# A change to a kernel

A Trainium2 kernel in Tile. Each change is traced through the code before it is run; then its result is given, and at the end why.

## The inputs

From the reference program:

~~~python
kernel_name = 'mk_conv_preact_d2_conv_nhwc512_b660c7'
def setup_inputs(seed: int = 0):
    np.random.seed(seed)
    _w = jnp.asarray
    def _rec_inputs():
        import jax
        import jax.numpy as jnp
        _gk = jax.random.key(seed)
        x = -0.0002928 + 1 * jax.random.normal(jax.random.fold_in(_gk, 1), (8, 32, 32, 512), jnp.float32)
        return x
    x = _rec_inputs()
    def _L0_conv_setup():
        import jax, jax.numpy as jnp
        import numpy as np
        DIM = 512
        HEAD_DIM = 32
        NUM_HEADS = DIM // HEAD_DIM
        SCALE = HEAD_DIM ** (-0.5)
        key = jax.random.key(seed)
        k1, k2, k3 = jax.random.split(key, 3)
        B, H, W, C = (8, 32, 32, DIM)
        x = jax.random.normal(k1, (B, H, W, C), dtype=jnp.float32)
        w_qkv = jax.random.normal(k2, (C, 3 * C), dtype=jnp.float32) * C ** (-0.5)
        w_proj = jax.random.normal(k3, (C, C), dtype=jnp.float32) * C ** (-0.5)
        b_proj = jnp.zeros((C,), dtype=jnp.float32)
        return {'x': x, 'w_qkv': w_qkv, 'w_proj': w_proj, 'b_proj': b_proj}
    _L0_conv_all = _L0_conv_setup()
    _L0_conv_in = {k: v for k, v in _L0_conv_all.items() if k in ('w_qkv', 'w_proj', 'b_proj', )}
    del _L0_conv_all
    def _L1_conv_setup():
        import jax, jax.numpy as jnp
        import numpy as np
        NUM_HEADS = 4
        KEY_DIM = 128
        def rel_to_abs(rel):
            B, heads, L, ww, dim = rel.shape
            flat = rel.reshape(B, heads, L, ww * (2 * ww - 1))[:, :, :, ww - 1:-1]
            return flat.reshape(B, heads, L, ww, 2 * (ww - 1))[..., :ww]
        def relative_logits(pos_q, pos_emb_w, pos_emb_h):
            q_w = jnp.transpose(pos_q, (0, 3, 1, 2, 4))
            rel_w = jnp.einsum('bhxyd,dr->bhxyr', q_w, pos_emb_w)
            rel_w = rel_to_abs(rel_w)
            q_h = jnp.transpose(pos_q, (0, 3, 2, 1, 4))
            rel_h = jnp.einsum('bhyxd,dr->bhyxr', q_h, pos_emb_h)
            rel_h = rel_to_abs(rel_h)
            rel_h = jnp.transpose(rel_h, (0, 1, 3, 2, 4))
            return rel_w[:, :, :, :, None, :] + rel_h[:, :, :, :, :, None]
        key = jax.random.key(seed)
        ks = jax.random.split(key, 7)
        B, H, W, C = (8, 32, 32, 512)
        emb = NUM_HEADS * KEY_DIM
        stddev = KEY_DIM ** (-0.5)
        return {'x': jax.random.normal(ks[0], (B, H, W, C), jnp.float32), 'Wq': jax.random.normal(ks[1], (C, emb), jnp.float32) * 0.02, 'Wk': jax.random.normal(ks[2], (C, emb), jnp.float32) * 0.02, 'Wv': jax.random.normal(ks[3], (C, emb), jnp.float32) * 0.02, 'Wo': jax.random.normal(ks[4], (emb, emb), jnp.float32) * 0.02, 'pos_emb_w': jax.random.normal(ks[5], (KEY_DIM, 2 * W - 1), jnp.float32) * stddev, 'pos_emb_h': jax.random.normal(ks[6], (KEY_DIM, 2 * H - 1), jnp.float32) * stddev}
    _L1_conv_all = _L1_conv_setup()
    _L1_conv_in = {k: v for k, v in _L1_conv_all.items() if k in ('Wq', 'Wk', 'Wv', 'Wo', 'pos_emb_w', 'pos_emb_h', )}
    del _L1_conv_all
    return {
        "x": x,
        "L0_conv_w_qkv": _L0_conv_in["w_qkv"],
        "L0_conv_w_proj": _L0_conv_in["w_proj"],
        "L0_conv_b_proj": _L0_conv_in["b_proj"],
        "L1_conv_Wq": _L1_conv_in["Wq"],
        "L1_conv_Wk": _L1_conv_in["Wk"],
        "L1_conv_Wv": _L1_conv_in["Wv"],
        "L1_conv_Wo": _L1_conv_in["Wo"],
        "L1_conv_pos_emb_w": _L1_conv_in["pos_emb_w"],
        "L1_conv_pos_emb_h": _L1_conv_in["pos_emb_h"],
    }
~~~

## The kernel

This version passes the check below. Parts that the changes do not touch are left out, as marked.

~~~python
import math
from contextlib import ExitStack, nullcontext
import concourse.bass as bass
import concourse.tile as tile
from concourse import mybir
from concourse.masks import make_identity
from concourse._compat import with_exitstack
F32 = mybir.dt.float32
BF16 = mybir.dt.bfloat16
I32 = mybir.dt.int32
AF = mybir.ActivationFunctionType
ALU = mybir.AluOpType
AX = mybir.AxisListType
PSUM = bass.MemoryType.PSUM
P = 128
# ... lines 16 to 18 left out
BLOCKS = 8
# ... lines 20 to 35 left out
):
    nc = tc.nc
    B, IH, IW, C = x.shape
    N = IH * IW
    CC = C // P
    NT = N // P
    NB = 512
    NH = N // NB
    D0 = 32
    H1, D1 = 4, 128
    HB = P // D0
    xf = x.rearrange("b h w c -> b (h w) c")
    of = out.rearrange("b h w c -> b (h w) c")
    consts = ctx.enter_context(tc.tile_pool(name="consts", bufs=1))
    mem = ctx.enter_context(tc.tile_pool(name="mem", bufs=1))
    small = ctx.enter_context(tc.tile_pool(name="small", bufs=1))
    psum = ctx.enter_context(tc.tile_pool(name="psum", bufs=1, space=PSUM))
    dram = ctx.enter_context(
        tc.tile_pool(name="scratch", bufs=1, space=bass.MemoryType.DRAM)
# ... lines 55 to 63 left out
    def wide_tile(name, shape=None):
        return wide[0][1].tile(shape or [P, NB // P, NB], F32, tag="ps", name=name, bufs=1)
    open_wide()
    def block(name, shape=None, dtype=F32):
        return mem.tile(shape or [P, CC, N], dtype, tag="block", name=name, bufs=BLOCKS)
    def chunks(block):
        return [block[:, i, :] for i in range(CC)]
    def bank(name, shape=None):
        return psum.tile(shape or [P, NB], F32, tag="bank", name=name, bufs=3)
# ... lines 73 to 95 left out
    mvs = [consts.tile([P, 32], F32, tag=f"mv{i}", name=f"mv{i}") for i in range(2)]
    for t in mvs:
        nc.gpsimd.memset(t, 0.0)
    n_checks = B * (CC + H1) * NH
# ... lines 100 to 102 left out
    HC, HN = CC // 2, NB // 2
# ... lines 104 to 106 left out
    class Matrix:
# ... lines 108 to 114 left out
        def add_up(self, engines, store, keep=False):
# ... lines 116 to 121 left out
            ):
                engine = engines[i]
                with tc.issue_after(last_form[0].ins) if engine is nc.vector else nullcontext():
# ... lines 125 to 139 left out
    ORDER = [0, 5, 1, 4, 6, 2, 3]
    FIRST_TWO, LAST_FIVE, LAST_ALONE = [0, 1], [5, 4, 6, 2, 3], [5, 6, 4, 3, 2]
    class Stream:
        def __init__(self, plan):
# ... lines 144 to 149 left out
            for _ in ORDER:
                self.ahead()
        def load(self, n, i):
            with tc.issue_after(self.behind.ins) if self.behind is not None else nullcontext():
                self.fetch(n, i)
        def fetch(self, n, i):
# ... lines 156 to 165 left out
            elif rows:
                for c in range(HC):
                    t = mem.tile([P, HN], F32, tag="w", name=f"w_{m.name}_{n}_{i}_{c}", bufs=16)
                    nc.sync.dma_start(t, src[:, c, :])
                    got.append(t)
            else:
                t = mem.tile([P, HC, P], F32, tag="w", name=f"w_{m.name}_{n}_{i}", bufs=16)
# ... lines 173 to 178 left out
        def take(self, i):
            got = self.tiles.pop((self.at, i)) if self.plan[self.at][2] else self.tiles[self.at, i]
            return got
        def ahead(self):
# ... lines 183 to 186 left out
            if use is not None:
                self.load(*use)
        def hold(self):
            self.held = True
            return
            yield
        def release(self):
            if self.waiting:
                self.waiting -= 1
                self.held = False
                self.ahead()
                self.held = self.waiting > 0
    put = [None]
    def put_away(xT, name):
        kept = []
        for cc in range(len(xT)):
            d = dram.tile([P, N], F32, tag="kept", name=f"d_{name}_{cc}", bufs=4 * CC)
            put[0] = nc.sync.dma_start(d, xT[cc])
            kept.append(d)
        return kept
    def fetch(kept, x):
        xT = chunks(x)
        for cc in range(CC):
            nc.sync.dma_start(xT[cc], kept[cc])
        return xT
    def by_blocks(dram_rows, at):
        return dram_rows.rearrange("(t j) c -> j t c", j=32)[:, :, at : at + 32]
    def load_blocks(b, cc, h):
        xs = mem.tile([P, NB // 32, 32], F32, tag="row", name=f"xs_{b}_{cc}_{h}", bufs=3)
        for a in range(P // 32):
            nc.sync.dma_start(
                xs[32 * a : 32 * a + 32],
                by_blocks(xf[b, h * NB : (h + 1) * NB, :], cc * P + 32 * a),
            )
        return xs.rearrange("p t i -> p (t i)")
    def statistics(st, xT, cc, name):
        for h in range(NH):
            look_at(st, xT[cc][:, h * NB : (h + 1) * NB], cc, h, name)
    def look_at(st, half, cc, h, name):
        if "mv" not in st:
# ... lines 227 to 237 stand in the diff
        )
    def group_norm(st, xT, name, after=None, behind=None, out=None, apart=False):
        mv = st.pop("mv")
        def averages(out, src, tag):
            total = small.tile([P, 2], F32, tag=f"total{tag}", name=f"total{tag}_{name}")
            nc.vector.tensor_reduce(
                total, src.rearrange("p (g k) -> p g k", k=GROUP_CHANNELS), axis=AX.X, op=ALU.add
            )
            nc.vector.tensor_scalar(
                out.rearrange("p (g k) -> p g k", k=GROUP_CHANNELS),
                total.unsqueeze(2).to_broadcast([P, 2, GROUP_CHANNELS]),
                1.0 / GROUP_CHANNELS,
                None,
                op0=ALU.mult,
            )
        turned = small.tile([P, 32], F32, tag="turned", name=f"turned_{name}")
        with tc.issue_after(after().ins) if after is not None else nullcontext():
            nc.vector.transpose(turned, mv)
        avg = small.tile([P, 2, 32], F32, tag="avg", name=f"avg_{name}")
        averages(avg[:, 0, :], turned, 0)
        nc.vector.tensor_sub(turned, turned, avg[:, 0, :])
        nc.vector.tensor_mul(turned, turned, turned)
        averages(avg[:, 1, :], turned, 1)
        back = small.tile([P, 2, 32], F32, tag="back", name=f"back_{name}")
        nc.vector.transpose(back.rearrange("p a c -> p (a c)"), avg.rearrange("p a c -> p (a c)"))
        mean = back[:, 0, :CC]
        var = small.tile([P, CC], F32, tag="var", name=f"var_{name}")
        nc.vector.scalar_tensor_tensor(
# ... lines 266 to 273 stand in the diff
            with tc.issue_after(behind().ins) if behind is not None else nullcontext():
                nc.vector.tensor_scalar(
                    xT[cc] if out is None else out[cc],
                    xT[cc],
                    mean[:, cc : cc + 1],
                    rstd[:, cc : cc + 1],
                    op0=ALU.subtract,
                    op1=ALU.mult,
                )
            if cc % 2 or apart:
                yield 0
    in_place = [False]
# ... lines 286 to 292 stand in the diff
    exps = [None]
    def by_columns(out, weights, moving, start, stop, open_sum=False):
        for g in range(P // 32):
            columns = slice(32 * g, 32 * g + 32)
            ins = nc.tensor.matmul(
                out[columns, :],
                weights[:, columns],
                moving,
                start=start,
                stop=stop,
                skip_group_check=open_sum,
            )
            if in_place[0]:
                tc.keep_in_program_order(ins)
        in_place[0] = False
    def forming(x, name, room=None, behind=None, into=None):
        a11, a12 = x[:, :HC, :NB], x[:, HC:, :NB]
        a21, a22 = x[:, :HC, NB:], x[:, HC:, NB:]
        if room is not None:
            s1, s2, s4 = [room[:, i, :].rearrange("p (c n) -> p c n", n=NB) for i in range(3)]
        else:
            s1, s2, s4 = [
                mem.tile([P, HC, NB], F32, tag=f"form{i}", name=f"f{i}_{name}", bufs=1)
                for i in (1, 2, 4)
            ]
        fs = [a11, a12, s4, a22, s1, s2, a21]
        if into is not None:
            into.extend(fs)
        for i, (op, out, one, other) in enumerate((
            (nc.vector.tensor_add, s1, a21, a22),
            (nc.vector.tensor_sub, s2, s1, a11),
            (nc.vector.tensor_sub, a21, a11, a21),
            (nc.vector.tensor_sub, s4, a12, s2),
        )):
            late = None
            if behind is not None:
                late = behind[i] if isinstance(behind, tuple) else behind
                late = late() if late is not None else None
            with tc.issue_after(late.ins) if late is not None else nullcontext():
                last_form[0] = op(out, one, other)
            yield 0
# ... lines 334 to 340 left out
    def snapshot(tag, name):
        return mem.tile([P, NB], F32, tag=tag, name=name, bufs=3 if tag == "e1" else 2)
    def taken(fs, u, rows):
        def product(out, i, start):
# ... lines 345 to 349 left out
                for t in range(2):
                    for c in range(HC):
                        by_columns(
                            out[:, t * HN : (t + 1) * HN],
                            f[:, c, (2 * u + t) * P : (2 * u + t + 1) * P],
                            w[c],
                            start and c == 0 and t == 0,
                            c == HC - 1,
                            True,
                        )
            stream.ahead()
        return product
    def seven(fs, u, rows, sink, name, hook=None):
        product = taken(fs, u, rows)
        x = bank(f"x_{name}")
        product(x, 0, True)
        p1 = snapshot("e1", f"p1_{name}")
        nc.scalar.copy(p1, x)
        yield HC
        y = bank(f"y_{name}")
        product(y, 5, True)
        a = snapshot("es1", f"a_{name}")
        reader[0] = begun[0] = nc.vector.tensor_add(a, y, p1)
        sink.early(p1, a)
        yield HC
        product(x, 1, False)
        sink.c11(x)
        yield HC
        product(y, 4, False)
        b = snapshot("es1", f"b_{name}")
        reader[0] = half_done[0] = nc.vector.tensor_add(b, y, p1)
        sink.middle(b)
        yield HC
        z = bank(f"z_{name}")
        product(z, 6, True)
        p7 = snapshot("e1", f"p7_{name}")
        nc.scalar.copy(p7, z)
        yield HC
        product(y, 2, False)
        sink.c12(y, p1)
        if hook is not None:
# ... lines 391 to 397 stand in the diff
        product = taken(fs, u, False)
        x = bank(f"x_{name}")
        product(x, 0, True)
        p1 = snapshot("e1", f"p1_{name}")
        nc.scalar.copy(p1, x)
        yield HC
        product(x, 1, False)
        sink.c11(x)
        yield HC
        return p1
    def five_last(fs, u, sink, name, p1):
        product = taken(fs, u, False)
        y = bank(f"y_{name}")
        product(y, 5, True)
        a = snapshot("es1", f"a_{name}")
        reader[0] = begun[0] = nc.vector.tensor_add(a, y, p1)
        sink.early(p1, a)
        yield HC
        product(y, 4, False)
        b = snapshot("es1", f"b_{name}")
        reader[0] = half_done[0] = nc.vector.tensor_add(b, y, p1)
        sink.middle(b)
        yield HC
        z = bank(f"z_{name}")
        product(z, 6, True)
        p7 = snapshot("e1", f"p7_{name}")
        nc.scalar.copy(p7, z)
        yield HC
        product(y, 2, False)
        sink.c12(y, p1)
        yield HC
        product(z, 3, False)
        sink.c21(z, a)
        sink.c22(b, p7)
        yield HC
    def five_alone(fs, u, sink, name, p1):
        product = taken(fs, u, False)
        y = bank(f"y_{name}")
        in_place[0] = True
        product(y, 5, True)
        a = snapshot("es1", f"a_{name}")
        begun[0] = nc.vector.tensor_add(a, y, p1)
        sink.early(p1, a)
# ... lines 441 to 451 left out
        sink.middle(b)
# ... lines 453 to 455 left out
        sink.c21(z, a)
        sink.c22(b, p7)
# ... lines 458 to 460 left out
        sink.c12(y, p1)
# ... lines 462 to 464 left out
    ):
# ... lines 466 to 472 left out
                for i in range(4):
                    stream.at = base + i % 2
                    if i == 0:
                        in_place[0] = True
                    behind_sums[0] = i > 1
                    yield next(parts[i % 2])
                behind_sums[0] = False
                for part in parts:
                    try:
                        next(part)
                    except StopIteration as end:
                        p1s.append(end.value)
                return
            for u in range(2):
                stream.unit(m, False, u)
                p1s.append((yield from two_first(early, u, sinks[u], f"{name}_{u}")))
        def beside(u):
            if u == 0:
                yield from sums
                return
            with tc.issue_after(begun[0].ins):
                done(0)
            yield 0
        begin, rest = (3, five_alone) if in_turn else (2, five_last)
        ahead = (next(sums) for _ in range(begin))
        if first is not None:
            ahead = chain(at_once(lambda: run(first)), ahead)
        yield from woven(products(), ahead, 0, 1)
        for u in range(2):
            stream.unit(m, False, u)
            yield from woven(rest(fs, u, sinks[u], f"{name}_{u}", p1s[u]), beside(u), 0, 1)
        done(1)
    class Plain:
        def __init__(self, dst, shape=lambda t: t):
            self.dst, self.shape = dst, shape
        def early(self, p1, a):
            pass
        def middle(self, b):
            pass
        def c11(self, x):
            nc.scalar.copy(self.dst[0][0], self.shape(x))
# ... lines 514 to 520 stand in the diff
    class Onto:
        def __init__(self, dst, bias=None, then=lambda n, h: None):
            self.dst, self.bias, self.then = dst, bias, then
        def gather(self, n, h, t):
            part = self.dst[n][h]
            nc.gpsimd.tensor_tensor(part, part, t, op=ALU.add)
        def add(self, n, h, t):
            part = self.dst[n][h]
            if self.bias is None:
                with tc.issue_after(last_form[0].ins) if behind_sums[0] else nullcontext():
                    nc.vector.tensor_add(part, t, part)
            else:
                nc.vector.scalar_tensor_tensor(
                    part, t, self.bias[n], part, op0=ALU.add, op1=ALU.add
                )
            self.then(n, h)
        def early(self, p1, a):
            self.gather(1, 0, p1)
            self.gather(0, 1, a)
        def middle(self, b):
            self.gather(1, 1, b)
        def c11(self, x):
            self.add(0, 0, x)
        def c12(self, y, p1):
            self.add(1, 0, y)
        def c21(self, z, a):
            self.add(0, 1, z)
        def c22(self, b, p7):
            self.add(1, 1, p7)
    def halves(x, u):
        return [[x[n * HC + u][:, h * NB : (h + 1) * NB] for h in range(NH)] for n in range(2)]
    def project_T(fs, m, y, name, units=(0, 1)):
        for u in units:
            stream.unit(m, False, u)
            yield from seven(fs, u, False, Plain(halves(y, u)), f"{name}_{u}")
    def project_rows(fs, m, y, name, hook=None, units=(0, 1)):
        for u in units:
            dst = [
                [y[:, h * (NT // 2) + 2 * u :, n * HN : (n + 1) * HN][:, :2] for h in range(NH)]
                for n in range(2)
            ]
            stream.unit(m, True, u)
            yield from seven(
# ... lines 564 to 566 left out
                Plain(dst, lambda t: t.rearrange("p (t n) -> p t n", n=HN)),
# ... lines 568 to 570 left out
    def normalise(dst, acc_sums, name, engine=nc.gpsimd):
        su = mem.tile([P, NB], F32, tag="rec", name=f"su_{name}", bufs=2)
        nc.scalar.copy(su, acc_sums)
        turned = mem.tile([P, NB], F32, tag="rec", name=f"tu_{name}", bufs=2)
        nc.vector.transpose(turned, su)
        few = turned.rearrange("p (t c) -> p t c", c=32)[:, :, 0]
        multiply(dst, few, few, su, name, engine)
    def added_up(out, esum, name):
        turned = mem.tile([P, NB], F32, tag="rec", name=f"tu_{name}", bufs=2)
# ... lines 580 to 583 left out
    def few_tile(name, n=1):
        return mem.tile([P, n, NB // 32], F32, tag=f"few{n}", name=name, bufs=3 if n == 1 else 1)
    def normalise_few(dst, few, name, engine=nc.gpsimd):
        su = mem.tile([P, NB], F32, tag="rec", name=f"su_{name}", bufs=2)
        multiply(dst, few, few_tile(f"sp_{name}")[:, 0, :], su, name, engine)
    def multiply(dst, few, spare, su, name, engine):
        rec = few_tile(f"rc_{name}")[:, 0, :]
        nc.vector.reciprocal(rec, few)
        at = check_at[0]
# ... lines 593 to 607 left out
        engine.tensor_tensor(dst, dst, su, op=ALU.mult)
    e_room = mem.tile([P, 3, HB, NB], F32, tag="e0", name="e_room", bufs=1)
    turn, sum_at = [0, 1], [2]
    def attention_0(q, k, v, b, blocks=range(NT)):
        steps = [(m, h, j) for m in (0, 2, 1, 3) for h in range(NH) for j in blocks]
        state = {}
        def front(m, h, j):
# ... lines 615 to 627 left out
            at = turn.pop(0)
# ... lines 629 to 636 left out
        def back(m, h, j, e):
            name = f"0_{b}_{m}_{h}_{j}"
            if j == blocks[0]:
                state["acc"] = psum.tile([P, NB], F32, tag="acc", name=f"acc_{name}", bufs=1)
# ... lines 641 to 653 left out
            if j != blocks[0]:
                with tc.issue_after(reader[0].ins) if beside_norm[0] else nullcontext():
# ... lines 656 to 662 left out
            su = psum.tile([P, NB], F32, tag="acc", name=f"sums_{name}", bufs=1)
# ... lines 664 to 673 left out
        for at in steps:
            if "ended" in state:
                finish(*state.pop("ended"))
            e = front(*at)
            if pending is not None:
                back(*pending)
            pending = (*at, e)
            yield 2
        back(*pending)
        yield 1
        finish(*state.pop("ended"))
    def position_logits(q, turned, pos, b):
# ... lines 686 to 690 left out
        for t in range(IW // (2 * G)):
# ... lines 692 to 716 left out
            for _ in range(1 if b == B - 1 else 2):
                yield 0
    class Seeds:
# ... lines 720 to 747 left out
        def load(self, i):
            if i >= H1 * NH * NT:
                return
            group, j = divmod(i, NT)
            h, c = divmod(group, NH)
# ... lines 753 to 755 left out
            if j == 0:
                to = self.columns[group] = mem.tile(
# ... lines 758 to 761 left out
            to = self.rows[i] = self.room[:, at // NH, (at % NH) * NB : (at % NH + 1) * NB]
# ... lines 763 to 765 left out
        def bring(self, to, rows):
            with tc.issue_after(self.last.ins) if self.last is not None else nullcontext():
                self.last = nc.sync.dma_start(to, rows)
        def add_up(self, upto):
            while self.summed < min(upto + 1, H1 * NH * NT):
# ... lines 771 to 775 left out
        def put(self, i, ps):
            self.add_up(i)
            rows = self.rows.pop(i)
            with tc.issue_after(exps[0].ins):
# ... lines 780 to 782 left out
    def attention_1(q, k, v, seeds, b, beside=0, final=False):
        steps = [(h, c, j) for h in range(H1) for c in range(NH) for j in range(NT)]
# ... lines 785 to 809 left out
        def front(i, h, c, j):
            name = f"1_{b}_{h}_{c}_{j}"
            ps = scores.pop(i)
# ... lines 813 to 815 left out
            e = mem.tile([P, NB], F32, tag="e1", name=f"e_{name}", bufs=3)
            with tc.issue_after(seeds.copied.ins):
                exps[0] = nc.scalar.activation(e, ps, AF.Exp, scale=1.0 / math.sqrt(D1))
            return e
        def back(h, c, j, e):
            name = f"1_{b}_{h}_{c}_{j}"
            aside = (h * NH + c + 1) * NT <= beside
# ... lines 823 to 826 left out
            with tc.issue_after(scored[0].ins):
# ... lines 828 to 834 left out
            if j == 1:
                state["esum"] = (
                    mem.tile([P, NB], F32, tag="es1", name=f"es_{name}", bufs=2)
# ... lines 838 to 845 left out
            with tc.issue_after(seeds.copied.ins):
                nc.scalar.copy(q[:, h, c * NB : (c + 1) * NB], acc)
            state["ended"] = (h, c, state["esum"])
        def finish(h, c, esum):
# ... lines 850 to 856 left out
            ins = nc.tensor.matmul(su, fold_flat, few, start=True, stop=True)
            tc.keep_in_program_order(ins)
# ... lines 859 to 863 left out
        for i, at in enumerate(steps):
# ... lines 865 to 869 left out
            if pending is not None:
                back(*pending)
# ... lines 872 to 874 left out
            if "ended" in state:
                ending = [finish(*state.pop("ended"))]
# ... lines 877 to 883 left out
        back(*pending)
        yield 0
        last = finish(*state.pop("ended"))
        for _ in range(3):
# ... lines 888 to 891 left out
        ends.append(closing())
        state["pool"].__exit__(None, None, None)
        open_wide()
    def load(b, st):
        x = xT = None
        parts = [(cc, h) for cc in range(CC) for h in range(NH)]
        if b > 1:
            yield from load_apart(b, st)
            return
        with tc.issue_after(put[0].ins):
            ahead = [load_blocks(b, *parts[i]) for i in range(2)]
        for i, (cc, h) in enumerate(parts):
            xs = ahead.pop(0)
            if i + 2 < len(parts):
                ahead.append(load_blocks(b, *parts[i + 2]))
            if h == 0:
                yield 0
            if x is None:
                x = block(f"x0T_{b}")
                xT = chunks(x)
            nc.vector.transpose(xT[cc][:, h * NB : (h + 1) * NB], xs)
            if h == NH - 1:
                statistics(st, xT, cc, f"0_{b}")
        yield 0
        st["kept"] = put_away(xT, f"0_{b}")
        yield from group_norm(st, xT, f"0_{b}")
        fs = st["xn"] = []
        done, read = lambda: summed[0], lambda: half_done[0]
        sums = st["sums0"] = forming(x, f"xn0_{b}", behind=(done, read, read, done), into=fs)
        yield next(sums)
        yield 0
        for _ in range(2):
            yield next(sums)
    def turn_ahead(b, st):
        parts = [(cc, h) for cc in range(CC) for h in range(NH)]
        ahead = [load_blocks(b, *parts[0])]
        st["kept"] = [
            dram.tile([P, N], F32, tag="kept", name=f"d_0_{b}_{cc}", bufs=4 * CC) for cc in range(CC)
        ]
        for i, (cc, h) in enumerate(parts):
# ... lines 932 to 938 stand in the diff
        st["x0"] = []
        st["norm0"] = group_norm(st, st["x0"], f"0_{b}", behind=lambda: added[0], apart=True)
        for _ in range(2):
            yield next(st["norm0"])
    def load_apart(b, st):
        x = block(f"x0T_{b}")
        st["x0"].extend(chunks(x))
        for kept, xT in zip(st["kept"], st["x0"]):
            with tc.issue_after(stream.behind.ins):
                nc.sync.dma_start(xT, kept)
            yield 0
        yield from st.pop("norm0")
        late, later_on = lambda: added[0], lambda: begun[0]
        fs = st["xn"] = []
        sums = st["sums0"] = forming(x, f"xn0_{b}", behind=(late, late, late, later_on), into=fs)
        for _ in range(3):
            yield next(sums)
    def load_first(st):
        rows = block("x_rows", [P, NT, C])
        for t in range(NT):
            queue = nc.scalar if t % 2 else nc.sync
            queue.dma_start(rows[:, t, :], xf[0, t * P : (t + 1) * P, :])
        for m in (WV0, WQ0, WK0):
# ... lines 962 to 967 stand in the diff
                banks = [whole[:, cc, :] for cc in range(CC)]
            else:
                banks = [bank(f"turned_1_{cc}") for cc in range(CC - 1)]
                banks.append(psum.tile([P, NB], F32, tag="acc", name="turned_1", bufs=1))
            for t in range(NT // NH):
                for cc in range(CC):
                    nc.tensor.transpose(
                        banks[cc][:, t * P : (t + 1) * P],
                        rows[:, h * (NT // NH) + t, cc * P : (cc + 1) * P],
                        ident,
                    )
# ... lines 979 to 989 stand in the diff
        st["xn"] = forms(xn, "xn0_0")
    def before_first(st):
        fs = st["xn"]
        st["v"] = block("v0_0", [P, NT, C])
        yield from project_rows(fs, WV0, st["v"], "v0_0", units=(0,))
        st["q0"] = block("q0_0")
        st["q"] = chunks(st["q0"])
        st["k"] = chunks(block("k0_0"))
        yield from project_T(fs, WQ0, st["q"], "q0_0", (0,))
        yield from project_T(fs, WK0, st["k"], "k0_0", (0,))
    def attention_first(st):
        values = project_rows(st["xn"], WV0, st["v"], "v0_0", units=(1,))
        steps = attention_0(st["q"], st["k"], st["v"], 0, [0, 1, 4, 5, 2, 3, 6, 7])
        for at, cost in enumerate(steps):
            if at < NT // 2:
                for _ in range(2):
                    next(values, None)
            yield cost
    def rest_of_first(st):
        fs = st.pop("xn")
        yield from project_T(fs, WQ0, st["q"], "q0_0", (1,))
        yield from project_T(fs, WK0, st["k"], "k0_0", (1,))
    def before_0(b, st, hook=None):
        fs = st["xn"]
        st["q0"] = block(f"q0_{b}")
        st["q"] = chunks(st["q0"])
        yield from woven(
            project_T(fs, WQ0, st["q"], f"q0_{b}"),
            chain(ends.pop() if ends else (), st.pop("sums0", ())),
            0,
            2 * len(ORDER),
            (0, 2),
        )
        st["k"] = chunks(block(f"k0_{b}"))
        yield from project_T(fs, WK0, st["k"], f"k0_{b}", (0,) if b == 1 else (0, 1))
        st["v"] = block(f"v0_{b}", [P, NT, C])
        yield from project_rows(fs, WV0, st["v"], f"v0_{b}", hook)
    def other_keys(b, st):
        yield from project_T(st["xn"], WK0, st["k"], f"k0_{b}", (1,))
    def after_0(b, st, hook=None):
        x = st["x1"] = block(f"x1T_{b}")
        xT = fetch(st["kept"], x)
# ... lines 1032 to 1035 left out
        def done(u):
            def look(u=u):
                for n in range(2):
                    statistics(st, xT, n * HC + u, f"1_{b}")
            if b == B - 1 and u:
# ... lines 1041 to 1048 left out
        fs = st.pop("ao0")
# ... lines 1050 to 1053 left out
    def norm_1(b, st, after=None, behind=None):
        xT = chunks(st["x1"])
        if "look" in st:
            with tc.issue_after(begun[0].ins):
                st.pop("look")()
        st["kept"] = put_away(xT, f"1_{b}")
        yield from group_norm(st, xT, f"1_{b}", after, behind)
    def sums_1(b, st):
        fs = st["xn1"] = []
        done = lambda: summed[0]
        sums = st["sums1"] = forming(
            st.pop("x1"), f"xn1_{b}", behind=(done, done, done, lambda: half_done[0]), into=fs
        )
        for _ in range(2):
            yield next(sums)
    def second(b, st):
        if "xn1" in st:
            fs, sums = st.pop("xn1"), st.pop("sums1")
        else:
            fs, sums = forms(st.pop("x1"), f"xn1_{b}"), iter(())
        q = st["ao"] = block(f"q1_{b}")
        turned = block(f"turned_{b}")
        def turn_over(u):
            for m in (u, u + HC):
                for h in range(NH):
                    with tc.issue_after(exps[0].ins):
                        nc.scalar.copy(
                            turned[:, m, :].rearrange("p (y h x) -> p h y x", h=NH, y=IW)[:, h],
# ... lines 1082 to 1086 left out
        yield from woven(queries(0), sums, 0, len(ORDER), (0, 3))
        yield from woven(queries(1), turn_over(0), 1, 1)
# ... lines 1089 to 1091 left out
        keys_and_values = chain(
# ... lines 1093 to 1098 left out
        def begin_spread():
            seeds.append(Seeds(pos, b, block(f"slots_{b}") if b == B - 1 else None))
            yield 0
        yield from woven(
            keys_and_values, chain(turn_over(1), position_logits(q, turned, pos, b), begin_spread()), 0, 1
# ... lines 1104 to 1108 left out
    def after_1(b, st, hook=None):
        fs = st.pop("ao1")
        xT = fetch(st["kept"], block(f"x2T_{b}"))
# ... lines 1112 to 1117 left out
    def put_out(b, st, xT, u):
        def put(n, h):
            m = n * HC + u
            ot = mem.tile([P, NB], F32, tag="row", name=f"ot_{b}_{m}_{h}", bufs=3)
            late = b == B - 2
            with tc.issue_after(added[0].ins) if late else nullcontext():
                nc.vector.transpose(ot, xT[m][:, h * NB : (h + 1) * NB])
            ot = ot.rearrange("p (t i) -> p t i", i=32)
            for a in range(P // 32):
                queue = nc.scalar if b == B - 1 and a % 2 else nc.sync
# ... lines 1128 to 1133 left out
        return put_later if b == B - 2 else put
    def late_output(st):
        for put in st.pop("late"):
            put()
            yield 0
    def after_last(b, st):
        x = st["ao"]
        xT = fetch(st["kept"], block(f"x2T_{b}"))
        sinks = [Onto(halves(xT, u), then=put_out(b, st, xT, u)) for u in range(2)]
        run(
            in_two_parts(
                x, WO, sinks, f"wo_{b}", behind=(None, None, None, lambda: begun[0]), in_turn=True,
                first=ends.pop(),
            )
        )
    def woven(main, side, start, gap, places=(0,)):
        for at, cost in enumerate(main):
            if at >= start and (at - start) % gap in places:
                cost += next(side, 0)
            yield cost
        yield from side
    def run(part):
        for _ in part:
            pass
    def side_by_side(first, rest, total, alone=0):
        steps = CC * NH * NT + 1 - alone
        done = 0
        at = -alone
        for _ in first:
            at += 1
            while done * steps < total * at:
                cost = next(rest, None)
# ... lines 1166 to 1169 left out
        run(rest)
# ... lines 1171 to 1174 left out
    def chain(*parts):
        for part in parts:
            yield from part
# ... lines 1178 to 1185 left out
    def later(part, *args):
        yield from part(*args)
    PRODUCT = 2 * len(ORDER) * HC
# ... lines 1189 to 1192 left out
    def units(m, rows=False):
        return [(m, rows, u, ORDER) for u in range(2)]
# ... lines 1195 to 1197 left out
    plan = [(m, m is WV0, u, ORDER) for u in range(2) for m in (WV0, WQ0, WK0)]
    for b in range(B + 1):
# ... lines 1200 to 1207 left out
        if b + 1 < B:
            plan += FIRST if b else units(WQ0) + units(WK0)[:1] + units(WV0, True)
    plan += in_parts(WO, LAST_ALONE)
    states = [{} for _ in range(B)]
    ends = []
    load_first(states[0])
# ... lines 1214 to 1219 left out
        yield 0
    def other_sums():
        for m in (WP, WQ1, WK1, WV1, WO):
            m.fetch(nc.gpsimd)
            m.add_up([nc.gpsimd] * 4, nc.gpsimd)
            yield 0
    run(woven(before_first(states[0]), key_sums(), 3, 1))
    for b in range(B + 1):
        rest, total = [], 0
        s = [None] * 2 + states + [None] * 2
        past, last, here, coming = s[b : b + 4]
        incoming = load(b + 1, coming) if coming is not None else iter(())
        def forms_0(b=b, st=here):
            st["ao0"] = forms(st["q0"], f"ao0_{b}")
        def forms_0_apart(b=b, st=here):
            st["ao0"] = yield from forming(st["q0"], f"ao0_{b}", behind=lambda: added[0])
        def forms_past(b=b, st=past):
            forms_1(b - 2, st)
        if last is not None:
            if past is not None:
                norm = norm_1(
                    b - 1,
                    last,
                    after=lambda: half_done[0],
                    behind=lambda: (summed if here is not None else reader)[0],
                )
                if coming is not None:
                    norm = chain(norm, later(sums_1, b - 1, last))
            else:
                norm = norm_1(b - 1, last, after=lambda: summed[0], behind=lambda: begun[0])
            first = after_0(b - 1, last, forms_past if past is not None else None)
            if ends:
                first = woven(first, ends.pop(), 0, 1)
            rest.append(first if past is not None else with_norm(first))
            total += PRODUCT
            if past is not None:
                rest.append(with_norm(woven(later(after_1, b - 2, past), norm, 3, 14, (0, 3, 6, 8, 9))))
                total += PRODUCT
            else:
                rest.append(chain(woven(other_keys(b, here), norm, 1, 1), marked()))
# ... lines 1260 to 1267 stand in the diff
            attention = later(
                lambda st, steps: attention_1(
                    *st.pop("at"), steps, here is None
                ),
                last,
                H1 * NT if shared else 0,
            )
            if shared:
                attention = woven(
                    (int(at < H1 * NT) for at, _ in enumerate(attention)),
                    forms_0_apart(),
                    H1 * NT + NT + 5,
                    NT,
                    (0, 1),
                )
                total += H1 * NT
            if here is None:
                incoming = later(late_output, past)
            if here is not None and coming is not None:
                rest.append(woven(attention, incoming, 3, 8, (0, 4)))
            else:
                rest.append(woven(attention, incoming, 4, 5))
        else:
            rest.append(woven(rest_of_first(here), incoming, 0, 1))
# ... lines 1292 to 1297 stand in the diff
            side_by_side(attention_first(here), chain(*rest), total, NT // 2)
        elif here is not None:
            side_by_side(attention_0(here["q"], here["k"], here["v"], b), chain(*rest), total)
        else:
            run(chain(*rest))
    after_last(B - 1, states[B - 1])
    close_wide()
    worst = small.tile([P, 1], F32, tag="worst", name="worst")
    with tc.issue_after(begun[0].ins):
        nc.vector.tensor_reduce(worst, checks, axis=AX.X, op=ALU.max)
    bad = small.tile([P, 1], F32, tag="bad", name="bad")
    nc.vector.tensor_scalar(bad, worst, SUM_BOUND, None, op0=ALU.is_gt)
    pool = ctx.enter_context(tc.tile_pool(name="verdict_room", bufs=1, space=PSUM))
    pf = pool.tile([P, 1], F32, tag="pf", name="pf", bufs=1)[:D0]
    nc.tensor.matmul(pf, ones, bad, start=True, stop=True)
    nc.vector.tensor_copy(flag[:D0], pf)
def both_paths(tc: tile.TileContext, *args: bass.AP):
    with tc.tile_pool(name="verdict", bufs=1) as verdict:
        flag = verdict.tile([P, 1], I32, tag="flag", name="flag")
        quick_path(tc, *args, flag)
        bad = tc.nc.values_load(flag[0:1, 0:1], min_val=0, max_val=P)
        with tc.If(bad > 0):
            general_path(tc, *args)
@with_exitstack
def general_path(
    ctx: ExitStack,
    tc: tile.TileContext,
    x: bass.AP,
    w_qkv: bass.AP,
    w_proj: bass.AP,
    b_proj: bass.AP,
    Wq: bass.AP,
    Wk: bass.AP,
    Wv: bass.AP,
    Wo: bass.AP,
    pos_w: bass.AP,
    pos_h: bass.AP,
    out: bass.AP,
):
    nc = tc.nc
    B, IH, IW, C = x.shape
    N = IH * IW
    CC = C // P
    NT = N // P
    NB = 512
    NH = N // NB
    H0, D0 = 16, 32
    H1, D1 = 4, 128
    HB = P // D0
    xf = x.rearrange("b h w c -> b (h w) c")
    of = out.rearrange("b h w c -> b (h w) c")
    consts = ctx.enter_context(tc.tile_pool(name="g_consts", bufs=1))
    big = ctx.enter_context(tc.tile_pool(name="g_big", bufs=5))
    work = ctx.enter_context(tc.tile_pool(name="g_work", bufs=2))
    small = ctx.enter_context(tc.tile_pool(name="g_small", bufs=4))
# ... lines 1353 to 1355 left out
    def load_weight(w, name, chunks=1):
        t = consts.tile([P, CC, w.shape[1]], F32, tag=name, name=name)
        src = w.rearrange("(cc p) n -> p cc n", p=P)
        n = w.shape[1] // chunks
# ... lines 1360 to 1400 left out
    def evacuate(dst, src, scale=None):
        turn[0] ^= 1
        if turn[0]:
            if scale is None:
                nc.scalar.copy(dst, src)
            else:
                nc.scalar.mul(dst, src, scale)
        elif scale is None:
            nc.vector.tensor_copy(dst, src)
        else:
            nc.vector.tensor_scalar_mul(dst, src, scale)
    def load_transposed(b):
        xT = big.tile([P, CC, N], F32, tag="big", name="g_xT")
# ... lines 1414 to 1429 left out
    def group_norm(xT, name):
        mv = small.tile([P, CC, 2], F32, tag="mv", name=f"mv_{name}")
        for cc in range(CC):
            st = small.tile([P, NH, 6], F32, tag="st", name=f"st_{name}_{cc}")
            for h in range(NH):
                nc.vector.bn_stats(st[:, h, :], xT[:, cc, h * NB : (h + 1) * NB])
            nc.vector.bn_aggr(mv[:, cc, :], st.rearrange("p h s -> p (h s)"))
        pm = ps_a.tile([P, CC], F32, tag="pa", name=f"pm_{name}")
        nc.tensor.matmul(pm, gavg, mv[:, :, 0], start=True, stop=True)
        mean = small.tile([P, CC], F32, tag="mean", name=f"mean_{name}")
        nc.vector.tensor_copy(mean, pm)
        off = small.tile([P, CC], F32, tag="off", name=f"off_{name}")
        nc.vector.tensor_sub(off, mv[:, :, 0], mean)
        nc.vector.tensor_mul(off, off, off)
        nc.vector.tensor_add(off, off, mv[:, :, 1])
        pv = ps_a.tile([P, CC], F32, tag="pa", name=f"pv_{name}")
        nc.tensor.matmul(pv, gavg, off, start=True, stop=True)
        var = small.tile([P, CC], F32, tag="var", name=f"var_{name}")
        nc.vector.tensor_scalar_add(var, pv, GN_EPS)
        rstd = small.tile([P, CC], F32, tag="rstd", name=f"rstd_{name}")
        nc.gpsimd.tensor_tensor(rstd, var, neg_half, op=ALU.pow)
        xn = big.tile([P, CC, N], F32, tag="big", name=f"xn_{name}")
        for cc in range(CC):
            nc.vector.tensor_scalar(
                xn[:, cc, :],
                xT[:, cc, :],
                mean[:, cc : cc + 1],
                rstd[:, cc : cc + 1],
# ... lines 1458 to 1461 left out
    def project_T(xn, w, col0, name, scale=None):
        yT = big.tile([P, CC, N], F32, tag="big", name=name)
        for m in range(CC):
            for h in range(NH):
# ... lines 1466 to 1490 left out
    def softmax_rows(ps, rsum, name):
        nmax = small.tile([P, 1], F32, tag="nmax", name=f"nmax_{name}")
# ... lines 1493 to 1496 left out
    def transpose_rows(e, dst, name):
        for g in range(NT // 4):
# ... lines 1499 to 1502 left out
            evacuate(dst[:, 4 * g : 4 * g + 4, :], pt)
    def attention_0(qT, kT, v, b):
# ... lines 1505 to 1507 left out
        def front(m, it, p):
            name = f"0_g_{m}_{it}_{p}"
            if p == 0:
                state[m, it] = (
                    small.tile([P, HB], F32, tag="rsum", name=f"rs_{name}"),
# ... lines 1513 to 1516 left out
            for h in range(NH):
# ... lines 1518 to 1530 left out
        def back(m, it, p, es):
# ... lines 1532 to 1550 left out
            rinv = small.tile([P, HB], F32, tag="rinv", name=f"ri_{name}")
# ... lines 1552 to 1561 left out
        for at in pairs:
            es = front(*at)
            if pending is not None:
                back(*pending)
            pending = (*at, es)
        back(*pending)
# ... lines 1568 to 1601 left out
    def attention_1(qT, kT, v, posT, b):
        aoT = big.tile([P, CC, N], F32, tag="big", name=f"ao1_g")
        QT = 2
        steps = [(h, it) for h in range(H1) for it in range(NT)]
        state = {}
        def front(h, it):
            name = f"1_g_{h}_{it}"
            if it % QT == 0:
                state[h, it // QT] = (
                    small.tile([P, QT], F32, tag="rsum", name=f"rs_{name}"),
# ... lines 1612 to 1616 left out
            for k in range(NH):
# ... lines 1618 to 1626 left out
        def back(h, it, e):
# ... lines 1628 to 1642 left out
            rinv = small.tile([P, QT], F32, tag="rinv", name=f"ri_{name}")
# ... lines 1644 to 1655 left out
        for at in steps:
            e = front(*at)
            if pending is not None:
                back(*pending)
            pending = (*at, e)
        back(*pending)
        return aoT
    def one_batch(b):
        xT = load_transposed(b)
# ... lines 1665 to 1669 left out
        for m in range(CC):
            for h in range(NH):
# ... lines 1672 to 1708 left out
    with tc.For_i(0, B, 1) as i:
# ... lines 1710 to 1722 left out
def kernel(**inputs):
# ... lines 1724 to 1728 left out
    for name in _INS:
        a = np.ascontiguousarray(inputs[name])
        arrays[f"in_{name}"] = a
        args.append(
            nc.dram_tensor(f"in_{name}", a.shape, mybir.dt.from_np(a.dtype), kind="ExternalInput").ap()
        )
    args.append(nc.dram_tensor("out_0", arrays["in_x"].shape, F32, kind="ExternalOutput").ap())
# ... lines 1736 to 1739 left out
~~~

## The check

Each version is built for the chip and then run in the instruction-level simulator with its race detector on. The run must end, and the outputs must be finite and agree with the reference within bounds. A version can fail by a data race, a semaphore race, a deadlock, NaN or inf, wrong values, a read of memory that it has not written, or a refusal by the build. The simulator fills memory that was never written with NaN and refuses most reads of bytes that still belong to an earlier tile. Tile gives a tile its slot at its first write; tiles of one tag take their slots in the order in which the code first writes them, while other ready work may be reordered; a deadlock over slots is found when the kernel is built. The race detector takes semaphore waits and drains, with what follows from them, as order. Queue order serves between TensorE's matmuls and transposes, except in the row-tile case below; on another engine it does not order a compute instruction's write after an earlier compute instruction's read, whatever the distance. It also counts as data races, when nothing orders them, two engines on one PSUM bank and 32-partition quadrant, reads included; two matmuls from different row tiles of one tiling mode into one bank and quadrant; and two Pool instructions in which different Q7 cores both read or both write the same 16 partitions, the cores being counted from each operand's start partition. A wait on an engine's compute instruction covers its earlier compute instructions. Most reads of SBUF or PSUM bytes last written under another tensor's name are refused, padding included.

## Change 1, to the kernel above

~~~diff
--- before.py
+++ after.py
@@ -227,11 +227,13 @@
             st["mv"] = mvs[0]
             mvs.reverse()
         if h == 0:
-            st["st"] = small.tile([P, NH, 6], F32, tag=f"st{name[0]}", name=f"st_{name}_{cc}", bufs=1)
+            st["st"] = small.tile([P, NH, 6], F32, tag="st", name=f"st_{name}_{cc}", bufs=1)
         s = st["st"]
         nc.vector.bn_stats(s[:, h, :], half)
         if h < NH - 1:
             return
+        aggregate(st, s, cc)
+    def aggregate(st, s, cc):
         nc.vector.bn_aggr(
             st["mv"][:, : 2 * CC].rearrange("p (s c) -> p c s", c=CC)[:, cc, :],
             s.rearrange("p h s -> p (h s)"),
@@ -266,8 +268,10 @@
             var, back[:, 0, CC : 2 * CC], GN_EPS, back[:, 1, :CC], op0=ALU.add, op1=ALU.add
         )
         if apart:
+            mean = small.tile([P, CC], F32, tag="mean0", name=f"mean_{name}")
+            nc.vector.tensor_copy(mean, back[:, 0, :CC])
             yield 0
-        rstd = small.tile([P, CC], F32, tag="rstd", name=f"rstd_{name}")
+        rstd = small.tile([P, CC], F32, tag="rstd0" if apart else "rstd", name=f"rstd_{name}")
         nc.gpsimd.tensor_tensor(rstd, var, neg_half, op=ALU.pow)
         yield 0
         for cc in range(CC):
@@ -286,7 +290,7 @@
     behind_sums = [False]
     begun = [None]
     half_done = [None]
-    reader = [None]
+    reader, closed = [None], [None]
     summed = [None]
     beside_norm = [False]
     added = [None]
@@ -391,7 +395,7 @@
             hook()
         yield HC
         product(z, 3, False)
-        sink.c21(z, a)
+        closed[0] = sink.c21(z, a) or closed[0]
         sink.c22(b, p7)
         yield HC
     def two_first(fs, u, sink, name):
@@ -514,7 +518,7 @@
         def c12(self, y, p1):
             nc.vector.tensor_add(self.dst[1][0], self.shape(y), self.shape(p1))
         def c21(self, z, a):
-            nc.vector.tensor_add(self.dst[0][1], self.shape(z), self.shape(a))
+            return nc.vector.tensor_add(self.dst[0][1], self.shape(z), self.shape(a))
         def c22(self, b, p7):
             s = self.shape
             nc.gpsimd.tensor_tensor(self.dst[1][1], s(b), s(p7), op=ALU.add)
@@ -932,7 +936,8 @@
             if i + 1 < len(parts):
                 ahead.append(load_blocks(b, *parts[i + 1]))
             t = mem.tile([P, NB], F32, tag="row", name=f"xt_{b}_{cc}_{h}", bufs=3)
-            nc.vector.transpose(t, ahead.pop(0))
+            with tc.issue_after((closed if h == 0 else half_done)[0].ins):
+                nc.vector.transpose(t, ahead.pop(0))
             look_at(st, t, cc, h, f"0_{b}")
             nc.sync.dma_start(st["kept"][cc][:, h * NB : (h + 1) * NB], t)
             yield 0
@@ -962,6 +967,9 @@
             m.fetch(nc.sync)
         x = block("x0T_0")
         xT = chunks(x)
+        looks = mem.tile([P, NB], F32, tag="row", name="looks", bufs=3)
+        looks = looks[:, : CC * NH * 6].rearrange("p (c h s) -> p c h s", c=CC, s=6)
+        looks = [looks[:, cc] for cc in range(CC)]
         for h in range(NH):
             if h == 0:
                 whole = wide_tile("turned_0")
@@ -979,11 +987,14 @@
             for cc in (0, 2, 1, 3):
                 part = xT[cc][:, h * NB : (h + 1) * NB]
                 nc.scalar.copy(part, banks[cc])
+                nc.vector.bn_stats(looks[cc][:, h, :], banks[cc])
         idle = wide_tile("idle")
         for t in range(6):
             nc.tensor.matmul(idle[:, t % CC, :], ident, rows[:, t, :], start=True, stop=True)
+        st["mv"] = mvs[0]
+        mvs.reverse()
         for cc in (0, 2, 1, 3):
-            statistics(st, xT, cc, "0_0")
+            aggregate(st, looks[cc], cc)
         st["kept"] = put_away(xT, "0_0")
         xn = block("xn0_0")
         run(group_norm(st, xT, "0_0", out=chunks(xn)))
@@ -1260,8 +1271,6 @@
                 total += PRODUCT // 2
             rest.append(later(second, b - 1, last))
             total += SECOND
-            if coming is not None:
-                rest = [woven(chain(*rest), later(turn_ahead, b + 1, coming), 3, 6)]
             if past is not None and coming is not None:
                 total -= 1
             shared = here is not None and coming is None
@@ -1292,6 +1301,9 @@
             total += PRODUCT
         if coming is not None:
             before = later(before_0, b + 1, coming, forms_0 if last is not None else None)
+            if b + 2 < B:
+                n = len(ORDER)
+                before = woven(before, later(turn_ahead, b + 2, states[b + 2]), n - 1, n, (0, 4))
             rest.append(before if last is not None else woven(before, other_sums(), 2, 7))
             total += 3 * PRODUCT - PRODUCT // 2
         if b == 0:
~~~

### Trace

1. Hunks in order.
 - `look_at`: tags `st0` and `st1` become one tag `st` (bufs=1). `bn_aggr` moves into `aggregate(st, s, cc)`.
 - `group_norm`: with `apart`, `mean` is copied into a new tile `mean0`, and rstd uses tag `rstd0`.
 - `closed` is a new list, set in `seven` from `sink.c21`. `Plain.c21` now returns its instruction.
 - `turn_ahead`: each transpose is issued after `closed` (h=0) or `half_done` (h=1).
 - `load_first`: `looks`, one tile of tag `row`, receives `bn_stats` straight from the PSUM banks. `mv` is set by hand and `aggregate` replaces `statistics`.
 - Main loop: `turn_ahead(b + 1)` leaves the middle of iteration b, and `turn_ahead(b + 2)` is woven into `before_0(b + 1)`.

2. Does a single `st` slot meet two interleaved users? `turn_ahead` writes `s[:, 0, :]` at h=0, yields, and writes h=1 on a later trip. A `statistics` call in between would need the only slot, held by a tile that still has a write and a read to come, which is a slot deadlock if these depend on the new tile or on work behind it. The main part is now `before_0`: `project_T`, `project_rows`, the closing part in `ends`, the remaining sums and the `forms_0` hook. None of these printed calls `statistics`. The callers of `statistics` are `load(1)`, `after_0` through `done(u)`, and the delayed `look` in `norm_1`. `load(1)` sits in `woven(rest_of_first(here), incoming, 0, 1)`, an earlier element of the chain. `after_0` and `norm_1` are earlier elements too, and `woven` ends with `yield from side`, so each is drained before `before` starts. The attention running beside them has no `look_at` in its printed lines. The single slot suffices.

3. Count of trips. `turn_ahead` yields 8 times for the parts and twice for `norm0`, 10 in all. In `woven(before, ..., 6, 7, (0, 4))` the side moves at 6, 10, 13, 17, 20, 24, 27, 31, 34, 38. `before_0(1)` has 14 + 7 + 14 = 35 main trips, so 9 land inside and the rest is drained by `yield from side`. For b + 1 > 1 there are 42 and all 10 land. Trip 6 is the last yield of a unit, just after `c21`; trip 10 is the fourth yield of the next unit, just after `half_done[0]` is set.

4. Is `closed[0]` None at its first `.ins`? `before_first` runs `seven` with `Plain` sinks before the loop, so it holds a VectorE add. A sink of class `Onto` returns None from `c21`, and `or closed[0]` keeps the old one. `half_done[0]` is set in the same `seven`. Both instructions precede the transpose in program order, so the added edges point backwards.

5. Is the prepared state there when `load_apart` asks for it? Iteration b runs `load(b + 1)`. For b=1 this needs batch 2, prepared in iteration 0 (0 + 2 < 8). For b=6 it needs batch 7, prepared in iteration 5 (7 < 8). Iteration 6 prepares nothing, and iteration 7 has no `coming`. `load(1)` takes the plain path. `st["kept"]`, `st["x0"]` and `st["norm0"]` are therefore all present; `xT` in the generator is the same list that `extend` fills later.

6. What survives from the suspended `norm0` while `norm_1` of another batch runs? Its generator stops after the rstd `pow`. Later reads are `mean[:, cc]` and `rstd[:, cc]`. `back` (bufs=1) will be retaken by `norm_1(b)` in the next iteration, and a mean left there would need that slot. The copy `nc.vector.tensor_copy(mean, back[:, 0, :CC])` moves it to `mean0`, and `rstd0` keeps the other apart. The `rstd` of `norm_1` has its own tag. The next `mean0` is first written in `before_0`, after `incoming` has read the previous one. `var`, `turned` and `avg` have no reader left.

7. `mvs` holds two tiles. Batch 0 takes A, batch 1 takes B, `turn_ahead(2)` takes A, whose reader `nc.vector.transpose(turned, mv)` for batch 0 was traced long before. Each `turn_ahead` reads its own mv before it ends. No third collection is open.

8. DRAM tag `kept` holds groups of CC = 4 tiles. During `turn_ahead(b + 2)` in iteration b the live groups are 0_b (fetched by `after_0` in b + 1), 0_{b+1}, 1_{b-1} (fetched by `after_1` in b + 1), and the new 0_{b+2}: 4 groups of 4, exactly 16. `after_0(b)` fetches 0_b at its start, before `norm_1(b)` stores 1_b. `after_1(b - 1)` then fetches 1_{b-1} before 0_{b+3} is written.

9. Tag `row`, 3 slots. In `turn_ahead` at most xs_i, xs_{i+1} and t_i are alive, as the loop was already built for. Slots come back through an earlier transpose or an earlier store. `put_out` tiles belong to `after_1`, drained before `before`; the delayed outputs run only when `here` is None. `looks` is one tile, fully read before `load(1)` needs its second and third; at worst a load waits on `aggregate`.

10. Are the bytes of `looks` complete? CC * NH * 6 = 48 of 512 columns are viewed as [P, 4, 2, 6]. For each h all four cc receive 6 values; `aggregate` reads [P, 12] of one cc, both h written. Nothing beyond column 48 is read. `bn_aggr` writes columns cc and CC + cc of mv, as before.

11. `bn_stats` reads PSUM on VectorE: one PSUM input of 512 fp32, one bank, SBUF output. The Trainium skill's PSUM page says that ScalarE and VectorE reads of one bank and quadrant collide. `nc.scalar.copy(part, banks[cc])` and `nc.vector.bn_stats(..., banks[cc])` are exactly such a pair. Both address the same tensor, and Tile serialises two engines on one bank within a tensor. For h=0 the four banks are slices of one `whole` tile, for h=1 separate tiles. `idle` takes the wide slot only after both readers release it. The values are those that the copy would hold.

12. Space: two tiles of 4 floats come in (32 B) and one of 12 floats goes (48 B); no material growth. `mean0` is an ordinary VectorE copy, and the `pow` operands keep their shapes.

13. Queue pressure: the row loads share the sync queue with weights. A load waits for slots freed by transposes whose issue edges lead to adds earlier in the program. Nothing in the printed lines makes such an add wait for a later load.

14. Weighing: no certain fault appears. The riskiest new access is the pair of PSUM readers, closed by the same-tensor bank ordering. The moved `st` use is closed by the drain in `woven`. The forecast is a pass, with the remaining risk a slot deadlock in left-out lines.

Verdict before the run: it passes the check (chance of passing: 80 in 100).

### Result

The version passed the check.

## Why change 1 passed

A near version deadlocked:

~~~text
DeadlockException: Deadlock detected!
Tile back_1_0_3079 (needed by I-3080, InstStreamTranspose from kernel.py::264) is waiting for a slot of tag 'back' of pool 'small' (bufs=1); all of that tag's slots are held by back_0_2_2631.
Tile w_k1_18_1_3442 (needed by I-3443, InstDMACopy from kernel.py::173) is waiting for a slot of tag 'w' of pool 'mem' (bufs=16); all of that tag's slots are held by w_k1_18_0_3401, w_k1_18_5_3429, w_q1_16_0_3028, w_q1_16_1_3108, w_q1_16_2_3178, w_q1_16_3_3189, w_q1_16_4_3121, w_q1_16_5_3056, w_q1_16_6_3151, w_q1_17_0_3226, w_q1_17_1_3266, w_q1_17_2_3347, w_q1_17_3_3373, w_q1_17_4_3293, w_q1_17_5_3254, w_q1_17_6_3335.
[cut]
~~~

From that version to this one:

~~~diff
--- before.py
+++ after.py
@@ -228,5 +228,5 @@
             mvs.reverse()
         if h == 0:
-            st["st"] = small.tile([P, NH, 6], F32, tag=f"st{name[0]}", name=f"st_{name}_{cc}", bufs=1)
+            st["st"] = small.tile([P, NH, 6], F32, tag="st", name=f"st_{name}_{cc}", bufs=1)
         s = st["st"]
         nc.vector.bn_stats(s[:, h, :], half)
@@ -269,6 +269,8 @@
         )
         if apart:
+            mean = small.tile([P, CC], F32, tag="mean0", name=f"mean_{name}")
+            nc.vector.tensor_copy(mean, back[:, 0, :CC])
             yield 0
-        rstd = small.tile([P, CC], F32, tag="rstd", name=f"rstd_{name}")
+        rstd = small.tile([P, CC], F32, tag="rstd0" if apart else "rstd", name=f"rstd_{name}")
         nc.gpsimd.tensor_tensor(rstd, var, neg_half, op=ALU.pow)
         yield 0
@@ -289,5 +291,5 @@
     begun = [None]
     half_done = [None]
-    reader = [None]
+    reader, closed = [None], [None]
     summed = [None]
     beside_norm = [False]
@@ -394,5 +396,5 @@
         yield HC
         product(z, 3, False)
-        reader[0] = sink.c21(z, a) or reader[0]
+        closed[0] = sink.c21(z, a) or closed[0]
         sink.c22(b, p7)
         yield HC
@@ -935,5 +937,5 @@
                 ahead.append(load_blocks(b, *parts[i + 1]))
             t = mem.tile([P, NB], F32, tag="row", name=f"xt_{b}_{cc}_{h}", bufs=3)
-            with tc.issue_after(reader[0].ins):
+            with tc.issue_after((closed if h == 0 else half_done)[0].ins):
                 nc.vector.transpose(t, ahead.pop(0))
             look_at(st, t, cc, h, f"0_{b}")
~~~

The weak place is the suspended `norm0`. `turn_ahead(b + 2)` now runs beside `before_0(b + 1)` and takes `norm0` past its `pow`. The per-channel `tensor_scalar` calls wait for `load_apart` in the next iteration. Before that, `norm_1(b)` writes its own `back` and `rstd`, each with a single slot.

The near version left `mean = back[:, 0, :CC]`, so `back_0_2` stayed held for those late reads. Its message names this pair: `back_1_0` waits for tag 'back', held by `back_0_2`. The releasing reads are issued behind `added[0]`, an add of `attention_1(0)`, which itself needs `norm_1(0)`, so the slot cannot come free. The weight load waiting on tag 'w' is likely the stalled stream behind it; the message is cut and does not show that link.

Here `nc.vector.tensor_copy(mean, back[:, 0, :CC])` ends the last use of `back` before the yield. The `rstd0` tag removes the same conflict for `rstd`, which the shown message does not name. The rule comes from the message and the check's terms: a one-slot tag cannot serve a second tile while the first has reads to come, and it deadlocks when those reads wait for work that needs the second tile. The near diff also changes `st` and the `reader`/`closed` edges. No run separates these, and nothing shown ties them to the 'back' line. The deadlock was found at build, so nothing reaches a chip.

The trace in hindsight. Step 6 decided it: it predicted that a mean left in `back` "would need that slot", which is what the near version's message shows. Its stop after the `rstd` `pow` and its later reads of `mean` and `rstd`, made when `load_apart` resumes the generator, check out.

Step 9 is false in "`put_out` tiles belong to `after_1`": `after_last` also builds its sinks with `put_out`. That runs after the loop and harms nothing; the use inside `after_1` is in left-out lines.

Recounts hold: 10 side trips, 9 of them within 35 main trips; 16 live `kept` tiles; 48 columns of `looks`; 32 B in and 48 B out.

Steps 2 and 13 lean partly on left-out lines or slot-pool behaviour. The pass settles that no slot deadlock arises and that the checker accepts both PSUM readers.

To carry over. When a generator that normalises is moved so that it stays suspended across another batch's norm, list every tile it reads after resuming and check that no one-slot tag among them is first written by the other norm meanwhile.
